# A change to a kernel

A Trainium2 kernel in raw Bass. Each change is traced through the code before it is run; then its result is given, and at the end why.

## The inputs

From the reference program:

~~~python
kernel_name = 'mk_seq_postln_d1_jaxref_r8_fe6ef7'
_drawn_inputs = setup_inputs
def setup_inputs(seed: int=0):
    np.random.seed(seed)
    _w = jnp.asarray
    def _L0_attn_setup():
        import jax, jax.numpy as jnp
        import numpy as np
        D = 128
        H = 16
        DH = D // H
        key = jax.random.key(seed)
        ks = jax.random.split(key, 7)
        s = 0.02
        return {'z': jax.random.normal(ks[0], (8, 128, D), dtype=jnp.float32), 'ln_w': jnp.ones((D,), dtype=jnp.float32), 'ln_b': jnp.zeros((D,), dtype=jnp.float32), 'W_qkv': jax.random.normal(ks[1], (D, 3 * D), dtype=jnp.float32) * s, 'b_qkv': jnp.zeros((3 * D,), dtype=jnp.float32), 'W_proj': jax.random.normal(ks[2], (D, D), dtype=jnp.float32) * s, 'b_proj': jnp.zeros((D,), dtype=jnp.float32)}
    _L0_attn_in = _L0_attn_setup()
    def _L0_ffn_setup():
        import jax, jax.numpy as jnp
        import numpy as np
        D = 128
        N_EXP = 8
        TOP_K = 1
        key = jax.random.key(seed)
        ks = jax.random.split(key, 7)
        s = 0.02
        return {'x': jax.random.normal(ks[0], (4, 256, D), jnp.float32), 'gate_w': jax.random.normal(ks[1], (D, N_EXP), jnp.float32) * s, 'gate_b': jnp.zeros((N_EXP,), jnp.float32), 'w1': jax.random.normal(ks[2], (N_EXP, D, 4 * D), jnp.float32) * s, 'b1': jnp.zeros((N_EXP, 4 * D), jnp.float32), 'w2': jax.random.normal(ks[3], (N_EXP, 4 * D, D), jnp.float32) * s, 'b2': jnp.zeros((N_EXP, D), jnp.float32)}
    _L0_ffn_in = _L0_ffn_setup()
    _d = {'L0_attn_z': _L0_attn_in['z'], 'L0_attn_ln_w': _L0_attn_in['ln_w'], 'L0_attn_ln_b': _L0_attn_in['ln_b'], 'L0_attn_W_qkv': _L0_attn_in['W_qkv'], 'L0_attn_b_qkv': _L0_attn_in['b_qkv'], 'L0_attn_W_proj': _L0_attn_in['W_proj'], 'L0_attn_b_proj': _L0_attn_in['b_proj'], 'L0_ffn_gate_w': _L0_ffn_in['gate_w'], 'L0_ffn_gate_b': _L0_ffn_in['gate_b'], 'L0_ffn_w1': _L0_ffn_in['w1'], 'L0_ffn_b1': _L0_ffn_in['b1'], 'L0_ffn_w2': _L0_ffn_in['w2'], 'L0_ffn_b2': _L0_ffn_in['b2']}
    _x0 = _d['L0_attn_z']
    _d['L0_attn_z'] = jax.random.normal(jax.random.fold_in(jax.random.key(seed), 1), (8, 512, 128), dtype=_x0.dtype)
    del _x0
    return _d
def setup_inputs(seed=0):
    import zlib
    import numpy as np
    out = dict(_drawn_inputs(seed))
    spreads = {'L0_attn_ln_w': (1.0, 0.6),
     'L0_attn_ln_b': (0.0, 0.8),
     'L0_attn_b_qkv': (0.0, 0.665),
     'L0_attn_b_proj': (0.0, 0.1),
     'L0_ffn_gate_b': (0.0, 0.5),
     'L0_ffn_b1': (0.0, 0.8),
     'L0_ffn_b2': (0.0, 0.474)}
    factors = {'L0_attn_W_qkv': 8.0,
     'L0_attn_W_proj': 4.265,
     'L0_ffn_gate_w': 3.063,
     'L0_ffn_w1': 5.991,
     'L0_ffn_w2': 5.461}
    for name, (base, spread) in spreads.items():
        noise = np.random.default_rng([zlib.crc32(name.encode()), seed]).standard_normal(out[name].shape)
        drawn = base * np.exp(spread * noise) if base else spread * noise
        out[name] = jnp.asarray(drawn.astype(out[name].dtype))
    for name, factor in factors.items():
        out[name] = (out[name] * factor).astype(out[name].dtype)
    return out
~~~

## The kernel

This version passes the check below. Parts that the changes do not touch are left out, as marked.

~~~python
import concourse.bass as bass
from concourse import mybir
from contextlib import ExitStack
F32 = mybir.dt.float32
BF16 = mybir.dt.bfloat16
I32 = mybir.dt.int32
U32 = mybir.dt.uint32
ALU = mybir.AluOpType
ACT = mybir.ActivationFunctionType
AX = mybir.AxisListType
P = 128
B, S, D = 8, 512, 128
H, DH = 16, 8
E, FF = 8, 512
QB = S // P
TILES = B * QB
GRP = 4
NG = H // GRP
UNITS = B * NG
PARTS = 3
ROWS = PARTS * PARTS * DH
KROWS = 96
HW = 32
EPS = 1e-5
SCALE = DH ** -0.5
ROW = D + 2
CAP = TILES * P + P
STEP = 8
NT = -(-(TILES + E - 1) // STEP) * STEP
GROUP = 4
# ... lines 31 to 37 left out
IN_RANGE = "the table is made of these values"
ROUND = 1.5 * 2.0 ** 23
def build(nc, z, ln_w, ln_b, w_qk, w_v, b_qk, b_v, w_proj, b_proj, gate_w, gate_b, w1, b1t, w2, b2, out):
    ctx = ExitStack()
    with ctx:
        def sb(name, shape, dt=F32):
            return ctx.enter_context(nc.sbuf_tensor(name, shape, dt))
# ... lines 45 to 48 left out
        routed = nc.dram_tensor("routed", (E * CAP, ROW), F32).ap()
        ident = sb("ident", [P, P])
        ident_b = sb("ident_b", [P, P], BF16)
        below = sb("below", [P, P], BF16)
        ones_b = sb("ones_b", [P, P], BF16)
        zero_rows = sb("zero_rows", [PARTS, S], BF16)
        one_rows = sb("one_rows", [PARTS, S], BF16)
        half = sb("half", [P, QB])
        ln_wc, ln_bc = sb("ln_wc", [P, 1]), sb("ln_bc", [P, 1])
        b_qkc = sb("b_qkc", [P, 2])
        wqk_sb = sb("wqk_sb", [P, 2 * D])
        wv_sb = sb("wv_sb", [P, D])
        bv_col = sb("bv_col", [P, 1])
        bv_rep = sb("bv_rep", [P, P])
        wp_sb = sb("wp_sb", [P, D])
        bp_sb = sb("bp_sb", [P, D])
        gw_sb = sb("gw_sb", [P, E])
        gb_sb = sb("gb_sb", [P, E])
        w1_sb = sb("w1_sb", [P, E * WCOLS])
        w2_sb = sb("w2_sb", [P, E * FC * D])
        x_sb = sb("x_sb", [P, TILES, D])
        v_all = sb("v_all", [P, TILES, D])
        mv = sb("mv", [P, TILES, 2])
        ve = sb("ve", [P, TILES])
        rstd = sb("rstd", [P, TILES])
        zstats = sb("zstats", [P, TILES, 6])
        zn = sb("zn", [P, 2, QB, D])
        znT = sb("znT", [P, 2, S])
        rest = sb("rest", [P, 2, 2, S])
        parts = sb("parts", [P, 2, 2, PARTS, S], BF16)
        qs = sb("qs", [KROWS, NG, GRP, S], BF16)
        ks = sb("ks", [KROWS, NG, GRP, S], BF16)
        vs = sb("vs", [P, NG, QB, GRP, HW])
# ... lines 82 to 86 left out
        oT = sb("oT", [P, NG, S])
# ... lines 88 to 99 left out
        onehot = sb("onehot", [P, QB, E], BF16)
        ranks = sb("ranks", [P, 2, QB, E])
        base = sb("base", [P, QB + 1, E])
# ... lines 103 to 109 stand in the diff
        pad_row = sb("pad_row", [P, ROW])
        count, tiles_of, ends0, ends1, weight_of = (sb(n, [1, E]) for n in
                                                    ("count", "tiles_of", "ends0", "ends1", "weight_of"))
        after, after_w = sb("after", [1, NT, E - 1]), sb("after_w", [1, NT, E - 1])
# ... lines 114 to 121 left out
        res = oT[:, 0:2].rearrange("p h (k d) -> p h k d", d=D)
        final = oT[:, 2:4].rearrange("p h (k d) -> p h k d", d=D)
        fstats = sb("fstats", [P, 2, GROUP, 6])
        fmean, fvar, frstd, fshift = (sb(n, [P, GROUP]) for n in ("fmean", "fvar", "frstd", "fshift"))
        res_number = sb("res_number", [P, GROUP], I32)
# ... lines 127 to 138 stand in the diff
            chosen_ok xT_ok xTc_ok mm1_ok gelu_ok mm2_ok yb_ok res_ok number_ok fstat_ok
            fmom_link frstd_ok final_ok""".split()
        sm = {n: sem(n) for n in names}
        pr = {n: [sem(f"{n}{k}") for k in range(2)] for n in
              "zn_ok zT_ok znT_ok q_ok k_ok v_ok hi_ok rest_ok mid_ok lo_ok v_all_ok".split()}
        z_in = [sem(f"z_in{b}") for b in range(B)]
        rows_in = [sem(f"rows_in{k}") for k in range(STEP)]
        loaded = [sem(f"unit_loaded{g}") for g in range(NG)]
        mrow_in = [sem(f"mrow_in{g}") for g in range(NG)]
        parts_out = [sem(f"parts_out{k}") for k in range(2)]
# ... lines 149 to 158 stand in the diff
            sq, dif, dd, both = (mom[:, k, :] for k in range(4))
            eng.tensor_tensor(sq, st[:, :, 2], st[:, :, 5], ALU.add).then_inc(sem_, 1)
            eng.tensor_tensor(dif, st[:, :, 1], st[:, :, 4], ALU.subtract).then_inc(sem_, 1)
            eng.tensor_tensor(both, st[:, :, 1], st[:, :, 4], ALU.add).then_inc(sem_, 1)
            eng.wait_ge(sem_, before + 3)
            eng.tensor_scalar(mean, both, 0.5, None, ALU.mult).then_inc(sem_, 1)
            eng.tensor_tensor(dd, dif, dif, ALU.mult).then_inc(sem_, 1)
            eng.wait_ge(sem_, before + 5)
            eng.tensor_scalar(dd, dd, 0.25, EPS, ALU.mult, ALU.add).then_inc(sem_, 1)
            eng.wait_ge(sem_, before + 6)
            eng.tensor_scalar(sq, sq, 1.0 / D, None, ALU.mult).then_inc(sem_, 1)
            eng.wait_ge(sem_, before + 7)
            eng.tensor_tensor(var, dd, sq, ALU.add).then_inc(sem_, 1)
        MOMENTS = 8
        @block.sync
        def _(sp):
# ... lines 175 to 200 stand in the diff
                                 .rearrange("o r j n -> (o r) j n")).then_inc(loaded[g], 16)
                    sp.dma_start(ks[r, g], k_parts[bass.ds(b, 1), s * DH:(s + PARTS) * DH,
                                                   GRP * g:GRP * (g + 1), :]
                                 .rearrange("o r j n -> (o r) j n")).then_inc(loaded[g], 16)
            def mrow_out(v, g):
                sp.wait_ge(sm["mrow_ok"], v + 1)
# ... lines 207 to 220 stand in the diff
            def slots(b, first, last, later, stored):
                for g in range(NG):
                    s = NG * b + g
# ... lines 224 to 235 stand in the diff
                        sp.wait_ge(sm["later_lo"], 2 * b)
                        store_parts(b + 1, 0)
            slots(0, True, False, True, False)
            w1e = w1_sb[:, :].rearrange("p (e c) -> p e c", e=E)
            sp.dma_start(w1e[:, :, 0:FF], w1.rearrange("e d f -> d e f"))\
              .then_inc(sm["moe_weights"], 16)
            sp.dma_start(w2_sb[:, :].rearrange("p (e c d) -> p (e c) d", e=E, d=D),
                         w2.rearrange("e (c f) d -> f (e c) d", f=P)).then_inc(sm["moe_weights"], 16)
            sp.dma_start(w1e[:, :, B1:B2], b1t).then_inc(sm["moe_weights"], 16)
            sp.dma_start(w1e[:, :, B2:WCOLS], b2.rearrange("(o e) d -> o e d", o=1).to_broadcast([P, E, D]))\
              .then_inc(sm["moe_weights"], 16)
            with sp.Fori(1, B - 2) as b:
                slots(b, False, False, True, True)
            slots(B - 2, False, False, False, True)
            slots(B - 1, False, True, False, False)
            def first_row(i):
                return nc.values_load(table[0:1, 0, bass.ds(i, 1)], engines=(mybir.EngineType.SP,), min_val=0,
# ... lines 253 to 260 stand in the diff
                for k in range(STEP):
                    at = first_row(STEP * (r + 1) + k)
                    sp.wait_ge(sm["fstat_ok"], STEP * r + k + 1)
                    load_rows(k, at)
            for h in range(2):
                sp.wait_ge(stored[h], 16 * NT // 2)
        @block.gpsimd
        def _(pool):
            pool.memset(ident[:, :], 0.0).then_inc(sm["ident_ok"], 1)
            pool.memset(ones_b[:, :], 1.0).then_inc(sm["ident_ok"], 1)
            pool.memset(half[:, :], -0.5)
            pool.wait_ge(sm["ident_ok"], 2)
            pool.affine_select(out=ident[:, :], in_=ident[:, :], compare_op=ALU.not_equal, fill=1.0, base=0,
# ... lines 274 to 281 stand in the diff
                pool.tensor_scalar(ve[:, r], mv[:, r, 1], EPS, None, ALU.add).then_inc(sm["ve_ok"], 1)
                pool.wait_ge(sm["ve_ok"], b + 1)
# ... lines 284 to 294 stand in the diff
                pool.iota(numbers[:, at:at + pat[0][1]], pattern=pat, base=start, channel_multiplier=ch)\
                    .then_inc(sm["consts2"], 1)
            pool.iota(token_i[:, :], pattern=[[P, QB]], base=0, channel_multiplier=1).then_inc(sm["consts2"], 1)
            pool.wait_ge(sm["consts2"], 6)
            pool.tensor_copy(numbers_f[:, :], numbers[:, :]).then_inc(sm["numbers_ok"], 1)
            pool.tensor_copy(token[:, :], token_i[:, :]).then_inc(sm["numbers_ok"], 1)
            pool.memset(pad_row[:, 0:D + 1], 0.0)
            pool.memset(pad_row[:, D + 1:ROW].bitcast(I32), FAR).then_inc(sm["numbers_ok"], 1)
            pool.wait_ge(sm["numbers_ok"], 3)
            pool.tensor_copy(base[:, QB, :], numbers_f[:, 0:E]).then_inc(sm["ranks_copied"], 1)
            pool.tensor_copy(y_sb[:, :, D + 1].bitcast(I32), token[:, :]).then_inc(sm["token_ok"], 1)
            def values(b, g):
# ... lines 307 to 313 stand in the diff
            pool.wait_ge(pr["v_all_ok"][1], 1)
            for b in range(2, B):
# ... lines 316 to 324 left out
            def twice(a):
                xb = x_sb[:, QB * (a + 2):QB * (a + 3), :]
                pool.wait_ge(sm["later_zn"], a + 1)
                pool.tensor_tensor(xb, xb, xb, ALU.add).then_inc(sm["later_twice"], 1)
                pool.wait_ge(sm["later_twice"], a + 1)
                pool.tensor_tensor(xb, xb, bp_sb[:, :].rearrange("p (o d) -> p o d", o=1)
                                   .to_broadcast([P, QB, D]), ALU.add).then_inc(sm["later_zb"], 1)
            def later_rests(a):
                for side in range(2):
                    pool.wait_ge(sm["later_hi"], 2 * a + side + 1)
# ... lines 335 to 348 left out
            def split_maxima(v):
# ... lines 350 to 356 left out
                pool.tensor_tensor(negm_r[:, :, :], m, hi, ALU.subtract).then_inc(sm["nm_link"], 1)
# ... lines 358 to 360 left out
                pool.tensor_tensor(lo, negm_r[:, :, :], mid, ALU.subtract).then_inc(sm["nm_ok"], 1)
            def norm_of(ob):
                pool.wait_ge(sm["ystat_ok"], QB * (ob + 1))
# ... lines 364 to 370 stand in the diff
                    pool.wait_ge(sm["place_link"], PL * ob + n)
                pool.wait_ge(sm["ranks_copied"], ob + 2)
                link(pool.tensor_copy(base[:, 0, :], base[:, QB, :]), 1)
                for t in range(QB):
                    link(pool.tensor_tensor(base[:, t + 1, :], base[:, t, :], ranks[:, 1, t, :], ALU.add), t + 2)
                link(pool.tensor_tensor(place[:, :, :], base[:, 0:QB, :], ranks[:, 0, :, :], ALU.add), QB + 2)
                link(pool.tensor_tensor(place[:, :, :], place[:, :, :], onehot[:, :, :], ALU.mult), QB + 3)
# ... lines 378 to 388 stand in the diff
                    .then_inc(sm["token_link"], 1)
                if nb < B - 1:
                    pool.wait_ge(sm["routed_out"], 16 * QB * nb)
                pool.wait_ge(sm["token_link"], nb)
                pool.tensor_copy(rows_of(nb)[:, :, D + 1].bitcast(I32), token[:, :]).then_inc(sm["token_ok"], 1)
            def slots(b, first, last, later):
                for g in range(NG):
                    if not (last and g == NG - 1):
                        split_maxima(NG * b + g + 1)
                    if not (first and g == 0) and not (last and g > 0):
# ... lines 399 to 405 stand in the diff
                    if g == 2:
                        if not first:
# ... lines 408 to 413 left out
                        later_lows(b)
            split_maxima(0)
# ... lines 416 to 431 stand in the diff
                moments(pool, fstats[:, h], fmean[:, :], fvar[:, :], sm["fmom_link"], (MOMENTS + 2) * n)
                pool.wait_ge(sm["fmom_link"], (MOMENTS + 2) * n + MOMENTS)
                pool.tensor_tensor(frstd[:, :], fvar[:, :], half[:, :], ALU.pow).then_inc(sm["fmom_link"], 1)
                pool.wait_ge(sm["fmom_link"], (MOMENTS + 2) * n + MOMENTS + 1)
# ... lines 436 to 443 stand in the diff
                        .then_inc(stored[h], 16)
            for n in range(NT // GROUP):
                store(n)
        @block.vector
        def _(dve):
            V = nc.vector
            def z_stats(b):
                dve.wait_ge(z_in[b], 16)
                for t in range(QB):
                    V.bn_stats(zstats[:, QB * b + t, :], x_sb[:, QB * b + t, :]).then_inc(sm["stat_link"], 1)
                dve.wait_ge(sm["stat_link"], QB * b + QB)
# ... lines 455 to 488 stand in the diff
            for b in range(2):
                xb = x_sb[:, QB * b:QB * (b + 1), :]
# ... lines 491 to 497 stand in the diff
                    dve.wait_ge(sm["nm_ok"], v - 1)
                dve.wait_ge(sm["max_ok"], n + 1)
# ... lines 500 to 502 left out
            def row_sums(ob, qb):
# ... lines 504 to 506 left out
                V.reciprocal(rec[:, :], by_head[:, :, DH]).then_inc(sm["rec_ok"], 1)
            def normalise(ob, qb):
                o = by_head
                dve.wait_ge(sm["rec_ok"], QB * ob + qb + 1)
                V.tensor_tensor(o_sb[:, qb, :].rearrange("p (h d) -> p h d", d=DH), o[:, :, 0:DH],
                                rec[:, :].rearrange("p (h o) -> p h o", o=1).to_broadcast([P, H, DH]),
                                ALU.mult).then_inc(sm["norm_ok"], 1)
# ... lines 514 to 554 left out
                V.tensor_reduce(total[:, :], ex[:, :, :], AX.X, ALU.add).then_inc(sm["total_ok"], 1)
# ... lines 556 to 560 left out
            def slots(b, first, last, later):
                for g in range(NG):
                    s = NG * b + g
                    more = not (last and g >= 2)
                    for kc in range(QB):
# ... lines 566 to 585 left out
                        if not first and (g, kc) in PROJECT_AT:
                            if PROJECT_AT[g, kc] == 0:
                                dve.wait_ge(sm["token_ok"], b)
                                dve.wait_ge(sm["later_zb"], b if not last else b - 1)
                            residual(b - 1, PROJECT_AT[g, kc], y_sb)
                    if not first and g == 3:
                        weight(b - 1, y_sb)
            for v in range(2):
# ... lines 594 to 602 stand in the diff
            slots(B - 2, False, False, False)
            slots(B - 1, False, True, False)
            ob = B - 1
# ... lines 606 to 615 left out
            def link(op):
                links[0] += 1
                op.then_inc(sm["route_link"], 1)
# ... lines 619 to 625 stand in the diff
            link(V.tensor_scalar(ends1[:, :], ends0[:, :], ROUND, None, ALU.add))
            link(V.tensor_scalar(tiles_of[:, :], ends1[:, :], -ROUND, None, ALU.add))
# ... lines 628 to 648 left out
            dve.wait_ge(sm["moe_weights"], 64)
            def choose(i, k):
                e = nc.values_load(table[0:1, 1, bass.ds(i, 1)], engines=(mybir.EngineType.DVE,), min_val=0,
                                   max_val=E - 1, skip_runtime_bounds_check_because=IN_RANGE)
                if not (isinstance(i, int) and i < GROUP):
                    dve.wait_ge(sm["gelu_ok"], i - GROUP + 1)
                    dve.wait_ge(sm["yb_ok"], i - GROUP + 1)
                V.tensor_copy(chosen[:, k % GROUP, :], w1_sb[:, bass.ds(e * WCOLS, WCOLS)])\
                 .then_inc(sm["chosen_ok"], 1)
            def add_bias(i, k, r):
                dve.wait_ge(rows_in[k], 16 * (r + 1))
                dve.wait_ge(sm["mm2_ok"], i + 1)
                V.tensor_tensor(yb[:, k % 2, :], ps[:, 4 + k % 2, 0:D], chosen[:, k % GROUP, B2:WCOLS], ALU.add)\
# ... lines 662 to 667 stand in the diff
                V.tensor_copy(res_number[:, c:c + 1], rows[:, k, D + 1:ROW].bitcast(I32)).then_inc(sm["number_ok"], 1)
                if c == GROUP - 1:
                    if not (isinstance(r, int) and r == 0):
                        dve.wait_ge(stored[h], 16 * GROUP * r)
# ... lines 672 to 674 left out
                V.bn_stats(fstats[:, h, c, :], res[:, h, c, :]).then_inc(sm["fstat_ok"], 1)
# ... lines 676 to 690 left out
            steps(NT // STEP - 1, False, True)
            add_bias(NT - 1, STEP - 1, NT // STEP - 1)
            combine(NT - 1, STEP - 1, NT // STEP - 1)
# ... lines 694 to 717 stand in the diff
                if not (isinstance(s, int) and s == 0 and kc < 2):
                    act.wait_ge(sm["pv_ok"], QB * s + kc - 1)
                k = GRP * (kc % 2) + 2 * jp
                A.activation(probs[:, k:k + 2, :], ps[:, 2 * jp:2 * jp + 2, :], ACT.Exp, scale=SCALE)\
                 .then_inc(sm["exp_ok"], 1)
            def copy_pv(s, g, b=None):
# ... lines 724 to 726 left out
                A.activation(oT[:, g, :], ps[:, 6, :], ACT.Copy).then_inc(sm["pv_copied"], 1)
            def copy_mrow(v):
                act.wait_ge(sm["mT_ok"], v + 1)
                A.activation(mrow[:, :], ps[0:PARTS * GRP, MISC, :], ACT.Copy).then_inc(sm["mrow_ok"], 1)
            def copy_oT(ob, qb):
                act.wait_ge(sm["oT_ok"], QB * ob + qb + 1)
                A.activation(oT_sb[:, :], ps[:, MISC, 0:P], ACT.Copy).then_inc(sm["oT_copied"], 1)
            def copy_x1T(ob):
                act.wait_ge(sm["x1T_ok"], ob + 1)
                A.activation(x1T[:, :], ps[:, MISC, :], ACT.Copy).then_inc(sm["x1T_copied"], 1)
# ... lines 737 to 739 left out
            def later_znT(a):
                act.wait_ge(sm["later_zT"], a + 1)
                A.activation(znT[:, 0, :], ps[:, MISC, :], ACT.Identity, bias=ln_bc[:, 0:1],
                             scale=ln_wc[:, 0:1]).then_inc(sm["later_znT"], 1)
# ... lines 744 to 797 left out
            slots(B - 2, False, False, False)
            slots(B - 1, False, True, False)
            copy_pv(UNITS - 1, NG - 1)
            for qb in range(QB):
# ... lines 802 to 807 stand in the diff
                    act.wait_ge(sm["mm1_ok"], i - 1)
                A.activation(xT[:, k % 2, :], ps[:, 0, 0:P], ACT.Copy).then_inc(sm["xTc_ok"], 1)
            def gelu(i, k):
# ... lines 811 to 813 left out
                for c in range(FC):
                    last = A.activation(hidT[:, k % 2, P * c:P * (c + 1)], ps[:, 1 + k % 2, P * c:P * (c + 1)],
                                        ACT.Gelu, bias=chosen[:, k % GROUP, B1 + c:B1 + c + 1])
                last.then_inc(sm["gelu_ok"], 1)
# ... lines 818 to 826 stand in the diff
                    if not (last and k >= STEP - 2):
# ... lines 828 to 834 stand in the diff
            copy_xT(1, 1)
            gelu(0, 0)
            steps(0, True, False)
            with act.Fori(1, NT // STEP - 1) as r:
# ... lines 839 to 842 left out
        def _(pe):
            T = nc.tensor
            pe.wait_ge(sm["ident_ok"], 5)
            for par in range(2):
                pe.wait_ge(pr["zn_ok"][par], 1)
# ... lines 848 to 859 stand in the diff
                                    wv_sb[:, :], start=True, stop=True)
                last.then_inc(pr["v_ok"][par], 1)
            pe.wait_ge(sm["bv_ok"], 1)
            T.matmul(ps[:, 0, 0:D], bv_rep[:, :], wp_sb[:, :], start=True, stop=True).then_inc(sm["bias_ok"], 1)
            for par in range(2):
# ... lines 865 to 873 stand in the diff
                    pe.wait_ge(sm["max_used"], n - 1)
                T.matmul(ps[:, 4 + qb % 2, :], qs[:, g, j, P * qb:P * (qb + 1)], ks[:, g, j, :],
# ... lines 876 to 894 left out
            def maxima_to_rows(v):
                pe.wait_ge(sm["nm_ok"], v + 1)
                for qb in range(QB):
                    last = T.matmul(ps[0:PARTS * GRP, MISC, P * qb:P * (qb + 1)],
                                    negm_p[:, qb].rearrange("p a j -> p (a j)"), ident_b[:, :],
                                    start=True, stop=True)
                last.then_inc(sm["mT_ok"], 1)
# ... lines 902 to 1016 left out
            def slots(b, first, last, later):
                for g in range(NG):
# ... lines 1019 to 1021 left out
                    if more:
                        pe.wait_ge(loaded[(g + 2) % NG], LOAD * (b + (g + 2) // NG + 1))
# ... lines 1024 to 1026 left out
                    for kc in range(QB):
# ... lines 1028 to 1037 left out
                        elif not (first and g == 0):
                            pv(s - 1, (g - 1) % NG, QB - 1)
                        ahead(kc, 3)
# ... lines 1041 to 1050 stand in the diff
            slots(B - 2, False, False, False)
            slots(B - 1, False, True, False)
            ob = B - 1
            pv(UNITS - 1, NG - 1, QB - 1)
            pe.wait_ge(sm["ranks_copied"], ob + 1)
# ... lines 1056 to 1060 left out
            pe.wait_ge(sm["y_ok"], TILES)
# ... lines 1062 to 1065 left out
            pe.wait_ge(sm["moe_weights"], 64)
            def expert_of(i):
                return nc.values_load(table[0:1, 1, bass.ds(i, 1)], engines=(mybir.EngineType.PE,), min_val=0,
                                      max_val=E - 1, skip_runtime_bounds_check_because=IN_RANGE)
# ... lines 1070 to 1136 left out
~~~

## The check

Each version is built for the chip and then run in the instruction-level simulator with its race detector on. The run must end, and the outputs must be finite and agree with the reference within bounds. A version can fail by a data race, a semaphore race, a deadlock, NaN or inf, wrong values, a read of memory that it has not written, or a refusal by the build. The simulator fills memory that was never written with NaN and refuses most reads of bytes that still belong to an earlier tile.

## Change 1, to the kernel above

~~~diff
--- before.py
+++ after.py
@@ -103,7 +103,7 @@
         place = sb("place", [P, QB, E])
         slot = sb("slot", [P, 2, QB], U32)
         token = sb("token", [P, QB])
-        pad_slot = sb("pad_slot", [P, E], U32)
+        pad_at = sb("pad_at", [1, E], I32)
         numbers = sb("numbers", [P, 2 * E + 1 + 2 * NT], I32)
         numbers_f = sb("numbers_f", [P, 2 * E + 1 + 2 * NT])
         token_i = sb("token_i", [P, QB], I32)
@@ -127,12 +127,12 @@
         out_number = sb("out_number", [P, 2, GROUP], I32)
         ps = ctx.enter_context(nc.psum_tensor("ps", [P, 8, 512], F32))
         MISC = 7
-        names = """consts consts2 weights moe_weights ident_ok stat_link stat_ok ve_ok rstd_ok ones_in bv_ok
+        names = """consts consts2 cleared qk_weights weights moe_weights ident_ok stat_link stat_ok ve_ok rstd_ok ones_in bv_ok
             bias_ok bias_added
             max_ok max_used nm_link nm_ok mT_ok mrow_ok pair_ok exp_ok vs_ok pv_ok pv_copied
             tr_ok rec_ok norm_ok oT_ok oT_copied proj_ok y_ok ystat_ok mom_link yrstd_ok x1_ok
             x1T_ok x1T_copied logits_ok lg_ok top_ok shifted_ok is_top_ok cand_ok found_ok onehot_ok ex_ok
-            total_ok weight_ok ranks_ok ranks_copied place_link token_link token_ok slot_ok pads_ok
+            total_ok weight_ok ranks_ok ranks_copied place_link token_link token_ok pads_ok pads_out
             link numbers_ok route_link table_ok routed_out
             later_zn later_twice later_zb later_zT later_znT later_q later_k later_qk_copied later_hi later_rest
             later_mid later_lo later_v
@@ -149,10 +149,16 @@
         stored = [sem(f"stored{h}") for h in range(2)]
         LOAD = 16 * 7
         STORE = 16 * 3
-        NP = 10
         block = ctx.enter_context(nc.Block())
         def rows_of(ob):
             return y_last if isinstance(ob, int) and ob == B - 1 else y_sb
+        def store_pads(eng, engine, experts):
+            eng.wait_ge(sm["pads_ok"], 1)
+            eng.wait_ge(sm["numbers_ok"], 3)
+            for e in experts:
+                at = nc.values_load(pad_at[0:1, e:e + 1], engines=(engine,), min_val=0, max_val=E * CAP - P,
+                                    skip_runtime_bounds_check_because=IN_RANGE)
+                eng.dma_start(routed[bass.ds(at, P), :], pad_row[:, :]).then_inc(sm["pads_out"], 16)
         def heads(rows_):
             return rows_[:, :].rearrange("p (o n) -> p o n", o=1).to_broadcast([PARTS, GRP, S])
         def moments(eng, st, mean, var, sem_, before):
@@ -175,26 +181,30 @@
             zt = z.rearrange("(t p) d -> p t d", p=P)
             col = lambda a: a.rearrange("(p o) -> p o", o=1)
             row = lambda a: a.rearrange("(o n) -> o n", o=1).to_broadcast([P, a.shape[0]])
-            for b in range(B):
+            def load_z(b):
                 sp.dma_start(x_sb[:, QB * b:QB * (b + 1), :], zt[:, QB * b:QB * (b + 1), :]).then_inc(z_in[b], 16)
-                if b == 1:
-                    with nc.allow_non_contiguous_dma(reason="a few columns of parameters"):
-                        for dst, src in ((ln_wc[:, :], col(ln_w)), (ln_bc[:, :], col(ln_b)),
-                                         (b_qkc[:, :], b_qk.rearrange("(s p) -> p s", p=P)),
-                                         (wqk_sb[:, :], w_qk), (wv_sb[:, :], w_v), (bv_col[:, :], col(b_v)),
-                                         (wp_sb[:, :], w_proj), (bp_sb[:, :], row(b_proj)),
-                                         (gw_sb[:, :], gate_w), (gb_sb[:, :], row(gate_b))):
-                            sp.dma_start(dst, src).then_inc(sm["weights"], 16)
+            load_z(0)
+            with nc.allow_non_contiguous_dma(reason="a few columns of parameters"):
+                for dst, src in ((ln_wc[:, :], col(ln_w)), (ln_bc[:, :], col(ln_b)),
+                                 (b_qkc[:, :], b_qk.rearrange("(s p) -> p s", p=P)), (wqk_sb[:, :], w_qk)):
+                    sp.dma_start(dst, src).then_inc(sm["qk_weights"], 16)
+                load_z(1)
+                for dst, src in ((wv_sb[:, :], w_v), (bv_col[:, :], col(b_v)), (wp_sb[:, :], w_proj),
+                                 (bp_sb[:, :], row(b_proj)), (gw_sb[:, :], gate_w), (gb_sb[:, :], row(gate_b))):
+                    sp.dma_start(dst, src).then_inc(sm["weights"], 16)
+            for b in range(2, B):
+                load_z(b)
             def store_parts(b, par):
                 sp.dma_start(q_parts[bass.ds(b, 1)].rearrange("o (t d) h n -> (o d h) t n", t=PARTS),
                              parts[:, par, 0]).then_inc(parts_out[par], 16)
                 kd = k_parts[bass.ds(b, 1)].rearrange("o (t d) h n -> (o d h) t n", t=5)
                 sp.dma_start(kd[:, 0:PARTS, :], parts[:, par, 1]).then_inc(parts_out[par], 16)
                 sp.dma_start(kd[:, PARTS:5, :], parts[:, par, 1, 0:2]).then_inc(parts_out[par], 16)
-            def load(b, g, parts_stored=None):
+            def zeros(g):
                 sp.dma_start(qs[ROWS:ROWS + PARTS, g, :, :], heads(zero_rows)).then_inc(loaded[g], 16)
-                if parts_stored is not None:
-                    parts_stored()
+            def ones(g):
+                sp.dma_start(ks[ROWS:ROWS + PARTS, g, :, :], heads(one_rows)).then_inc(sm["ones_in"], 16)
+            def load(b, g):
                 for s in range(PARTS):
                     r = slice(s * PARTS * DH, (s + 1) * PARTS * DH)
                     sp.dma_start(qs[r, g], q_parts[bass.ds(b, 1), :, GRP * g:GRP * (g + 1), :]
@@ -207,14 +217,19 @@
                 for a in range(PARTS):
                     sp.dma_start(qs[ROWS + a:ROWS + a + 1, g, :, :], mrow[GRP * a:GRP * (a + 1), :])\
                       .then_inc(mrow_in[g], 16)
-            sp.wait_ge(sm["consts"], 5)
-            for g in range(NG):
-                sp.dma_start(ks[ROWS:ROWS + PARTS, g, :, :], heads(one_rows)).then_inc(sm["ones_in"], 16)
+            sp.wait_ge(sm["consts"], 4)
+            ones(0)
+            zeros(0)
             sp.wait_ge(pr["lo_ok"][0], 2)
             store_parts(0, 0)
             sp.wait_ge(parts_out[0], STORE)
-            for g in range(3):
-                load(0, g)
+            load(0, 0)
+            sp.wait_ge(sm["cleared"], 2)
+            for g in range(1, NG):
+                ones(g)
+                if g < 3:
+                    zeros(g)
+                    load(0, g)
             sp.wait_ge(pr["lo_ok"][1], 2)
             store_parts(1, 1)
             mrow_out(0, 0)
@@ -224,12 +239,13 @@
                     if not (last and g > 0):
                         if not (first and g == 0):
                             sp.wait_ge(sm["pair_ok"], 2 * QB * s)
-                        if g == 1 and first:
-                            load(b + 1, 0, lambda: sp.wait_ge(parts_out[1], STORE))
-                        elif g == 1:
-                            load(b + 1, 0, lambda: sp.wait_ge(parts_out[0], STORE * (b + 1)))
-                        else:
-                            load(b + (g + 3) // NG, (g + 3) % NG)
+                        zeros((g + 3) % NG)
+                        if g == 1:
+                            if first:
+                                sp.wait_ge(parts_out[1], STORE)
+                            else:
+                                sp.wait_ge(parts_out[0], STORE * (b + 1))
+                        load(b + (g + 3) // NG, (g + 3) % NG)
                     if not (last and g == NG - 1):
                         mrow_out(s + 1, (g + 1) % NG)
                     if g == 0 and stored:
@@ -253,8 +269,10 @@
                                       max_val=E * CAP - P, skip_runtime_bounds_check_because=IN_RANGE)
             def load_rows(k, at):
                 sp.dma_start(rows[:, k, :], routed[bass.ds(at, P), :]).then_inc(rows_in[k], 16)
+            store_pads(sp, mybir.EngineType.SP, range(E // 2))
             sp.wait_ge(sm["table_ok"], 1)
-            sp.wait_ge(sm["routed_out"], 16 * (TILES + E))
+            sp.wait_ge(sm["routed_out"], 16 * TILES)
+            sp.wait_ge(sm["pads_out"], 16 * E)
             for k in range(STEP):
                 load_rows(k, first_row(k))
             with sp.Fori(0, NT // STEP - 1) as r:
@@ -274,8 +292,6 @@
                                pattern=[[-1, P]], channel_multiplier=1).then_inc(sm["ident_ok"], 1)
             pool.affine_select(out=below[:, :], in_=ones_b[:, :], compare_op=ALU.is_gt, fill=0.0, base=0,
                                pattern=[[1, P]], channel_multiplier=-1).then_inc(sm["ident_ok"], 1)
-            pool.wait_ge(sm["ident_ok"], 4)
-            pool.tensor_copy(ident_b[:, :], ident[:, :]).then_inc(sm["ident_ok"], 1)
             def rstd_of(b):
                 r = slice(QB * b, QB * (b + 1))
                 pool.wait_ge(sm["stat_ok"], b + 1)
@@ -284,11 +300,18 @@
                 pool.tensor_tensor(rstd[:, r], ve[:, r], half[:, :], ALU.pow).then_inc(sm["rstd_ok"], 1)
             rstd_of(0)
             rstd_of(1)
+            pool.wait_ge(sm["rstd_ok"], 2)
+            for t in (qs, ks):
+                pool.memset(t[64:KROWS, 1:NG, :, :].rearrange("p g j n -> p (g j n)").bitcast(U32), 0)\
+                    .then_inc(sm["cleared"], 1)
+            pool.wait_ge(sm["cleared"], 2)
+            pool.memset(vs[:, :, :, :, :], 0.0).then_inc(sm["cleared"], 1)
+            pool.wait_ge(sm["cleared"], 3)
+            pool.memset(vs[:, :, :, :, DH:DH + 1], 1.0).then_inc(sm["cleared"], 1)
             for side in range(2):
-                for par in range(2):
-                    pool.wait_ge(pr["mid_ok"][par], side + 1)
-                    pool.tensor_tensor(parts[:, par, side, 2], rest[:, par, side], parts[:, par, side, 1],
-                                       ALU.subtract).then_inc(pr["lo_ok"][par], 1)
+                pool.wait_ge(pr["mid_ok"][1], side + 1)
+                pool.tensor_tensor(parts[:, 1, side, 2], rest[:, 1, side], parts[:, 1, side, 1],
+                                   ALU.subtract).then_inc(pr["lo_ok"][1], 1)
             pool.memset(token[:, :], 0.0)
             for at, pat, start, ch in ((0, [[CAP, E]], 0, 0), (E, [[-1, E]], E, 0), (2 * E, [[0, 1]], 0, 1),
                                        (2 * E + 1, [[P, NT]], 0, 0), (2 * E + 1 + NT, [[1, NT]], 0, 0)):
@@ -307,7 +330,7 @@
                 src = v_all[:, QB * b:QB * (b + 1), GRP * DH * g:GRP * DH * (g + 1)]
                 pool.tensor_copy(vs[:, g, :, :, 0:DH], src.rearrange("p c (j d) -> p c j d", d=DH))\
                     .then_inc(sm["vs_ok"], 1)
-            pool.wait_ge(sm["consts"], 5)
+            pool.wait_ge(sm["cleared"], 4)
             pool.wait_ge(pr["v_all_ok"][0], 1)
             for g in range(NG):
                 values(0, g)
@@ -364,7 +387,7 @@
                 moments(pool, ystats, ymean[:, :], yvar[:, :], sm["mom_link"], MOMENTS * ob)
                 pool.wait_ge(sm["mom_link"], MOMENTS * (ob + 1))
                 pool.tensor_tensor(yrstd[:, :], yvar[:, :], half[:, :], ALU.pow).then_inc(sm["yrstd_ok"], 1)
-            def route(ob):
+            def slots_of(ob):
                 PL = QB + 7
                 def link(op, n):
                     op.then_inc(sm["place_link"], 1)
@@ -378,11 +401,13 @@
                 for n, w in ((4, 4), (5, 2), (6, 1)):
                     link(pool.tensor_tensor(place[:, :, 0:w], place[:, :, 0:w], place[:, :, w:2 * w], ALU.add),
                          QB + n)
-                link(pool.tensor_copy(slot[:, ob % 2, :], place[:, :, 0]), QB + 7)
+                link(pool.tensor_copy(slot[:, ob % 2, :], place[:, :, 0]), PL)
+            def scatter(ob):
                 pool.wait_ge(sm["weight_ok"], ob + 1)
                 pool.wait_ge(sm["x1_ok"], ob + 1)
                 for t in range(QB):
-                    pool.indirect_dma_start(routed[:, :], bass.IndirectOffsetOnAxis(ap=slot[:, ob % 2, t:t + 1], axis=0),
+                    pool.indirect_dma_start(routed[:, :],
+                                            bass.IndirectOffsetOnAxis(ap=slot[:, ob % 2, t:t + 1], axis=0),
                                             rows_of(ob)[:, t, :], None).then_inc(sm["routed_out"], 16)
             def next_numbers(nb):
                 pool.tensor_scalar(token[:, :], token[:, :], float(S), None, ALU.add)\
@@ -399,7 +424,8 @@
                         pool.wait_ge(sm["pv_ok"], QB * (NG * b + g))
                         values(b if g == 0 else b + 1, (g - 1) % NG)
                     if g == 0 and b > 1:
-                        route(b - 2)
+                        slots_of(b - 2)
+                        scatter(b - 2)
                         next_numbers(b - 1)
                     if g == 1 and later:
                         later_zn(b)
@@ -416,16 +442,12 @@
             for b in range(B):
                 slots(b, b == 0, b == B - 1, b < B - 2)
             next_numbers(B - 1)
-            route(B - 2)
+            slots_of(B - 2)
             norm_of(B - 1)
             x1_of(B - 1)
-            route(B - 1)
-            pool.tensor_scalar(pad_slot[:, :], base[:, QB, :], numbers_f[:, 2 * E:2 * E + 1], None, ALU.add)\
-                .then_inc(sm["pads_ok"], 1)
-            pool.wait_ge(sm["pads_ok"], 1)
-            for e in range(E):
-                pool.indirect_dma_start(routed[:, :], bass.IndirectOffsetOnAxis(ap=pad_slot[:, e:e + 1], axis=0),
-                                        pad_row[:, :], None).then_inc(sm["routed_out"], 16)
+            scatter(B - 2)
+            slots_of(B - 1)
+            scatter(B - 1)
             def store(n):
                 h = n % 2
                 pool.wait_ge(sm["fstat_ok"], GROUP * (n + 1))
@@ -436,8 +458,8 @@
                 pool.tensor_tensor(fshift[:, :], fmean[:, :], frstd[:, :], ALU.mult).then_inc(sm["fmom_link"], 1)
                 pool.wait_ge(sm["fmom_link"], (MOMENTS + 2) * (n + 1))
                 pool.tensor_scalar(fshift[:, :], fshift[:, :], -1.0, None, ALU.mult).then_inc(sm["frstd_ok"], 1)
-                pool.wait_ge(sm["final_ok"], n + 1)
                 for k in range(GROUP):
+                    pool.wait_ge(sm["final_ok"], GROUP * n + k + 1)
                     pool.indirect_dma_start(
                         out[:, :], bass.IndirectOffsetOnAxis(ap=out_number[:, h, k:k + 1].bitcast(U32), axis=0),
                         final[:, h, k, :], None, bounds_check=TILES * P - 1, oob_is_err=False)\
@@ -455,34 +477,36 @@
                 for t in range(QB):
                     last = V.bn_aggr(mv[:, QB * b + t, :], zstats[:, QB * b + t, :])
                 last.then_inc(sm["stat_ok"], 1)
-            def zn_of(b, k):
-                for t in range(QB):
-                    last = V.tensor_scalar(zn[:, k, t, :], x_sb[:, bass.ds(QB * b + t, 1), :]
-                                           .rearrange("p o d -> p (o d)"), mv[:, bass.ds(QB * b + t, 1), 0],
-                                           rstd[:, bass.ds(QB * b + t, 1)], ALU.subtract, ALU.mult)
+            def zn_of(b):
+                for t in range(QB):
+                    n = QB * b + t
+                    last = V.tensor_scalar(zn[:, b, t, :], x_sb[:, n, :], mv[:, n, 0:1], rstd[:, n:n + 1],
+                                           ALU.subtract, ALU.mult)
                 return last
+            V.memset(zero_rows[:, :], 0.0).then_inc(sm["consts"], 1)
+            V.memset(one_rows[:, :], 1.0).then_inc(sm["consts"], 1)
+            for t in (qs, ks):
+                V.memset(t[64:KROWS, 0, :, :].rearrange("p j n -> p (j n)").bitcast(U32), 0)\
+                 .then_inc(sm["consts"], 1)
             z_stats(0)
             z_stats(1)
-            V.memset(zero_rows[:, :], 0.0).then_inc(sm["consts"], 1)
-            V.memset(one_rows[:, :], 1.0).then_inc(sm["consts"], 1)
             for b in range(2):
                 dve.wait_ge(sm["rstd_ok"], b + 1)
-                zn_of(b, b).then_inc(pr["zn_ok"][b], 1)
-            for t in (qs, ks):
-                V.memset(t[64:KROWS, :, :, :].rearrange("p g j n -> p (g j n)").bitcast(U32), 0)\
-                 .then_inc(sm["consts"], 1)
-            dve.wait_ge(sm["weights"], 16 * NP)
+                zn_of(b).then_inc(pr["zn_ok"][b], 1)
+            dve.wait_ge(sm["weights"], 16 * 6)
             V.tensor_copy(bv_rep[:, :], bv_col[:, :].to_broadcast([P, P])).then_inc(sm["bv_ok"], 1)
-            for side, name in ((0, "q_ok"), (1, "k_ok")):
-                for par in range(2):
+            for par in range(2):
+                for side, name in ((0, "q_ok"), (1, "k_ok")):
                     dve.wait_ge(pr[name][par], 1)
                     dve.wait_ge(pr["hi_ok"][par], side + 1)
                     V.scalar_tensor_tensor(
                         out=rest[:, par, side], in0=ps[:, 2 + 2 * side + par, :], scalar=b_qkc[:, side:side + 1],
                         in1=parts[:, par, side, 0], op0=ALU.add, op1=ALU.subtract).then_inc(pr["rest_ok"][par], 1)
-            V.memset(vs[:, :, :, :, :], 0.0).then_inc(sm["link"], 1)
-            dve.wait_ge(sm["link"], 1)
-            V.memset(vs[:, :, :, :, DH:DH + 1], 1.0).then_inc(sm["consts"], 1)
+                if par == 0:
+                    for side in range(2):
+                        dve.wait_ge(pr["mid_ok"][par], side + 1)
+                        V.tensor_tensor(parts[:, par, side, 2], rest[:, par, side], parts[:, par, side, 1],
+                                        ALU.subtract).then_inc(pr["lo_ok"][par], 1)
             dve.wait_ge(sm["bias_ok"], 1)
             V.tensor_tensor(bp_sb[:, :], ps[:, 0, 0:D], bp_sb[:, :], ALU.add).then_inc(sm["bias_added"], 1)
             dve.wait_ge(sm["bias_added"], 1)
@@ -491,7 +515,8 @@
                 V.scalar_tensor_tensor(out=xb, in0=xb, scalar=2.0, in1=bp_sb[:, :]
                                        .rearrange("p (o d) -> p o d", o=1).to_broadcast([P, QB, D]),
                                        op0=ALU.mult, op1=ALU.add)
-            z_stats(2)
+            for b in range(2, B):
+                z_stats(b)
             def maximum(v, par, j, qb):
                 n = GRP * QB * v + QB * j + qb
                 if j == 0 and qb == 0 and not (isinstance(v, int) and v < 2):
@@ -594,9 +619,6 @@
                 for j in range(GRP):
                     for qb in range(QB):
                         maximum(v, v, j, qb)
-                    if (v, j) == (1, 0):
-                        for b in range(3, B):
-                            z_stats(b)
             slots(0, True, False, True)
             with dve.Fori(1, B - 2) as b:
                 slots(b, False, False, True)
@@ -619,7 +641,8 @@
                 dve.wait_ge(sm["route_link"], links[0])
             first_row = numbers_f[0:1, 2 * E + 1:2 * E + 1 + NT]
             tile_no = numbers_f[0:1, 2 * E + 1 + NT:]
-            dve.wait_ge(sm["pads_ok"], 1)
+            dve.wait_ge(sm["place_link"], (QB + 7) * (B - 1) + QB + 1)
+            V.tensor_copy(pad_at[:, :], base[0:1, QB, :]).then_inc(sm["pads_ok"], 1)
             link(V.tensor_tensor(count[:, :], base[0:1, QB, :], numbers_f[0:1, 0:E], ALU.subtract))
             c0 = count[:, :]
             link(V.tensor_scalar(ends0[:, :], c0, 1.0 / P, (P - 1) / (2.0 * P), ALU.mult, ALU.add))
@@ -662,6 +685,8 @@
                  .then_inc(sm["yb_ok"], 1)
             def combine(i, k, r):
                 h, c = k // GROUP, k % GROUP
+                if c == 0 and not (isinstance(r, int) and r == 0):
+                    dve.wait_ge(sm["final_ok"], GROUP * ((STEP // GROUP) * r + h - 1))
                 dve.wait_ge(sm["yb_ok"], i + 1)
                 V.scalar_tensor_tensor(out=res[:, h, c, :], in0=yb[:, k % 2, :], scalar=rows[:, k, D:D + 1],
                                        in1=rows[:, k, 0:D], op0=ALU.mult, op1=ALU.add).then_inc(sm["res_ok"], 1)
@@ -694,24 +719,36 @@
         @block.scalar
         def _(act):
             A = nc.scalar
-            act.wait_ge(sm["weights"], 16 * NP)
-            for par in range(2):
+            act.wait_ge(sm["ident_ok"], 4)
+            A.activation(ident_b[:, :], ident[:, :], ACT.Copy).then_inc(sm["ident_ok"], 1)
+            act.wait_ge(sm["qk_weights"], 16 * 4)
+            def first_znT(par):
                 act.wait_ge(pr["zT_ok"][par], 1)
                 A.activation(znT[:, par, :], ps[:, par, :], ACT.Identity, bias=ln_bc[:, 0:1],
                              scale=ln_wc[:, 0:1]).then_inc(pr["znT_ok"][par], 1)
-            for side, name in ((0, "q_ok"), (1, "k_ok")):
-                for par in range(2):
-                    act.wait_ge(pr[name][par], 1)
-                    A.activation(parts[:, par, side, 0], ps[:, 2 + 2 * side + par, :], ACT.Identity,
-                                 bias=b_qkc[:, side:side + 1]).then_inc(pr["hi_ok"][par], 1)
-                for par in range(2):
-                    act.wait_ge(pr["rest_ok"][par], side + 1)
-                    A.activation(parts[:, par, side, 1], rest[:, par, side], ACT.Copy)\
-                     .then_inc(pr["mid_ok"][par], 1)
-            for par in range(2):
+            def first_hi(par, side):
+                act.wait_ge(pr[("q_ok", "k_ok")[side]][par], 1)
+                A.activation(parts[:, par, side, 0], ps[:, 2 + 2 * side + par, :], ACT.Identity,
+                             bias=b_qkc[:, side:side + 1]).then_inc(pr["hi_ok"][par], 1)
+            def first_mid(par, side):
+                act.wait_ge(pr["rest_ok"][par], side + 1)
+                A.activation(parts[:, par, side, 1], rest[:, par, side], ACT.Copy).then_inc(pr["mid_ok"][par], 1)
+            def first_values(par):
                 act.wait_ge(pr["v_ok"][par], 1)
                 A.activation(v_all[:, QB * par:QB * (par + 1), :].rearrange("p c d -> p (c d)"),
                              ps[:, 6 + par, :], ACT.Copy).then_inc(pr["v_all_ok"][par], 1)
+            first_znT(0)
+            first_znT(1)
+            first_hi(0, 0)
+            first_hi(0, 1)
+            first_mid(0, 0)
+            first_mid(0, 1)
+            first_hi(1, 0)
+            first_hi(1, 1)
+            first_mid(1, 0)
+            first_mid(1, 1)
+            first_values(0)
+            first_values(1)
             def exps(s, kc, jp):
                 n = 2 * QB * s + 2 * kc + jp
                 act.wait_ge(sm["pair_ok"], n + 1)
@@ -802,6 +839,7 @@
                 copy_oT(B - 1, qb)
             copy_x1T(B - 1)
             gate_exp(B - 1)
+            store_pads(act, mybir.EngineType.Activation, range(E // 2, E))
             def copy_xT(i, k):
                 act.wait_ge(sm["xT_ok"], i + 1)
                 if not (isinstance(i, int) and i < 2):
@@ -818,9 +856,8 @@
             def finish(n, h):
                 act.wait_ge(sm["frstd_ok"], n + 1)
                 for k in range(GROUP):
-                    last = A.activation(final[:, h, k, :], res[:, h, k, :], ACT.Identity,
-                                        scale=frstd[:, k:k + 1], bias=fshift[:, k:k + 1])
-                last.then_inc(sm["final_ok"], 1)
+                    A.activation(final[:, h, k, :], res[:, h, k, :], ACT.Identity, scale=frstd[:, k:k + 1],
+                                 bias=fshift[:, k:k + 1]).then_inc(sm["final_ok"], 1)
             def steps(r, first, last):
                 for k in range(STEP):
                     i = STEP * r + k
@@ -828,7 +865,7 @@
                         copy_xT(i + 2, (k + 2) % STEP)
                     if not (last and k == STEP - 1):
                         gelu(i + 1, (k + 1) % STEP)
-                    if k % GROUP == GROUP - 2 and not (first and k < GROUP):
+                    if k % GROUP == GROUP - 1 and not (first and k < GROUP):
                         n = (STEP // GROUP) * r + k // GROUP - 1
                         finish(n, (k // GROUP - 1) % 2)
             copy_xT(0, 0)
@@ -848,12 +885,13 @@
                 for t in range(QB):
                     last = T.transpose(ps[:, par, P * t:P * (t + 1)], zn[:, par, t, :], ident[:, :])
                 last.then_inc(pr["zT_ok"][par], 1)
-            pe.wait_ge(sm["weights"], 16 * NP)
-            for side, name in ((0, "q_ok"), (1, "k_ok")):
-                for par in range(2):
-                    pe.wait_ge(pr["znT_ok"][par], 1)
+            pe.wait_ge(sm["qk_weights"], 16 * 4)
+            for par in range(2):
+                pe.wait_ge(pr["znT_ok"][par], 1)
+                for side, name in ((0, "q_ok"), (1, "k_ok")):
                     T.matmul(ps[:, 2 + 2 * side + par, :], wqk_sb[:, D * side:D * (side + 1)],
                              znT[:, par, :], start=True, stop=True).then_inc(pr[name][par], 1)
+            pe.wait_ge(sm["weights"], 16 * 6)
             for par in range(2):
                 for t in range(QB):
                     last = T.matmul(ps[:, 6 + par, P * t:P * (t + 1)], znT[:, par, P * t:P * (t + 1)],
@@ -865,9 +903,7 @@
                 pe.wait_ge(pr["rest_ok"][par], 2)
                 pe.wait_ge(pr["hi_ok"][par], 2)
                 pe.wait_ge(pr["v_all_ok"][par], 1)
-            pe.wait_ge(sm["bias_added"], 1)
-            pe.wait_ge(sm["consts"], 5)
-            pe.wait_ge(sm["ones_in"], 16 * NG)
+            pe.wait_ge(sm["consts"], 4)
             def maximum_scores(v, g, j, qb):
                 n = GRP * QB * v + QB * j + qb
                 if not (isinstance(n, int) and n < 2):
@@ -1041,10 +1077,15 @@
                         after_pv(b, g, kc, first, last, later)
             for v in range(2):
                 pe.wait_ge(loaded[v], LOAD)
+                if v == 1:
+                    pe.wait_ge(sm["cleared"], 2)
                 for j in range(GRP):
                     for qb in range(QB):
                         maximum_scores(v, v, j, qb)
-            maxima_to_rows(0)
+                    if (v, j) == (1, 0):
+                        pe.wait_ge(sm["bias_added"], 1)
+                        maxima_to_rows(0)
+            pe.wait_ge(sm["ones_in"], 16 * NG)
             slots(0, True, False, True)
             with pe.Fori(1, B - 2) as b:
                 slots(b, False, False, True)
~~~

### Trace

1. Hunks in order.
 - `pad_slot` becomes `pad_at` [1, E] I32. Semaphores `cleared`, `qk_weights` and `pads_out` are added and `slot_ok` goes. `store_pads` is new: plain DMAs into `routed` from SP and ACT.
 - SP: parameters split over `qk_weights` (4) and `weights` (6). `load` is split into `zeros` and `load`, and the loop of `ones_in` DMAs becomes `ones`. The first wait is `consts` 4, then `cleared` 2. Half of the pads go on SP.
 - Pool: the `ident_b` copy leaves. Clears of `qs`, `ks` for g=1..3 and of `vs` come in. `lo` stays for par 1 only. `route` is split into `slots_of` and `scatter`. `store` waits on `final_ok` per k.
 - DVE: `zn_of`, memsets of g=0, `lo` for par 0, all `z_stats` early, `pad_at`, and a `final_ok` wait in `combine`.
 - ACT: `ident_b`, reordered first q/k work, the other half of the pads, `finish` with one increment per k and moved to k%4==3.
 - PE: q/k order by par, `consts` 4, `cleared` 2 at v=1, `maxima_to_rows(0)` inside v=1. The `ones_in` wait moves after the first maxima.

2. Is `ident_ok` still sound? Pool gives 1 and 2 by memsets, 3 and 4 by the two selects. ACT does `act.wait_ge(sm["ident_ok"], 4)`, writes `ident_b` and makes it 5. PE waits for 5. Closed.

3. Weights: the qk group has four DMAs, and ACT and PE wait 64. The other group has six, and DVE and PE wait 96. DVE reads `b_qkc` in the `rest` op after `hi_ok`, which ACT raises after its `qk_weights` wait, so that read is ordered. `wv_sb` and `bv_rep` are read by PE after `weights` 96 and `bv_ok`.

4. First q/k chain. PE issues q0, k0, q1, k1 into banks 2, 4, 3, 5. ACT runs hi(0,0), hi(0,1), mid(0,0), mid(0,1), then par 1. DVE runs rest(0,0), rest(0,1), waits `mid_ok[0]` 1 and 2, writes the lows, then does par 1. Mid(0,0) needs only rest(0,0), already ahead of the DVE wait. Pool waits `mid_ok[1]` 1 and 2 and gives `lo_ok[1]` = 2. SP waits 2 on each. No cycle.

5. Clears. DVE clears partitions 64..95 of g=0 and `consts` reaches 4: two row memsets and two clears. Pool clears `[64:KROWS, 1:NG]`, 6144 bf16 read as 3072 uint32, contiguous and legal. SP holds the g=1.. DMAs on `cleared` 2. `vs` is cleared at 3 and its ones column at 4; `values` follow `cleared` 4. Closed.

6. Who writes `ks[72:75, 0]`, which PE reads in its first maxima? `ones(0)` is `sp.dma_start(ks[ROWS:ROWS + PARTS, g, :, :], heads(one_rows)).then_inc(sm["ones_in"], 16)`, with ROWS = 3·3·8 = 72. The read is `T.matmul(ps[:, 4 + qb % 2, :], qs[:, g, j, ...], ks[:, g, j, :],` with all KROWS = 96 partitions, so 72..74 are in it.

7. Which wait stands between them? Before the change PE had `pe.wait_ge(sm["ones_in"], 16 * NG)` before any maximum. Now PE has `consts` 4 and `pe.wait_ge(loaded[v], LOAD)`. `loaded[0]` = 112 is made of `zeros(0)` and six loads of rows 0..71; `ones(0)` is not one of them. SP itself waits on `lo_ok`, `parts_out[0]` and `cleared`, never on `ones_in`. The only remaining `ones_in` wait, 64, stands after both v loops, before `slots(0, ...)`.

8. Does the SP queue order it? `ones(0)` is issued ahead of `zeros(0)` and the loads. The Trainium skill on DMA states that completion is not FIFO per issuing engine and that only the full semaphore count, not an intermediate value, says that all data landed. `parts_out[0]` counts the increments of the stores alone. One caveat: a semaphore increment is a strongly ordered write on its SDMA engine, but the page says a later DMA may use fewer engines than an earlier one. Here `ones` has 3 partitions on its slowest dimension and the `ks` loads 24, so their engine counts differ, and relying on coverage is not a stated order. In g=0, a long time passes before the read. For v=1 the distance is shorter: `ones(1)`, `zeros(1)`, `load(0, 1)`, then PE waits `loaded[1]` 112 and `cleared` 2, and reads `ks[72:75, 1]`. `cleared` orders Pool's clear, not the DMA. The write and the read have no semaphore between them.

9. Would values suffer? `qs[72:75]` is zero for these scores by `zeros`, and `ks` there holds either the cleared 0 or 1. The product is 0 both ways. So no NaN and no wrong value; only the unordered access remains.

10. PSUM in the maxima. Scores use banks 4 and 5, after `rest_ok` 2 and `hi_ok` 2 for each par. `maxima_to_rows(0)` uses bank 7 after `v_all_ok` and `nm_ok` 1. `nm_ok` needs DVE's v=0 maxima and Pool's `split_maxima(0)`; PE issued all of v=0 before stopping, so no cycle. Bank 0 is protected by `bias_added` before the slots.

11. Routing. One `slots_of` has 11 links, and `base[:, QB]` is written by link 5. DVE waits 11·7 + 5 = 82 on `place_link`, which is that link of ob=7, then copies `pad_at`. Maximum row start is 7·4224 + 4096 = 33664 = E·CAP − P, within the tensor. Real rows lie below the pads, so the byte sets are disjoint. `scatter(6)` reads slot 0 and `y_sb`; `slots_of(7)` writes slot 1, whose reader `scatter(5)` is covered by `routed_out` 16·4·6 in `next_numbers(6)`. SP waits 16·32 on `routed_out` and 128 on `pads_out`; four and four DMAs give 128.

12. `pad_row`: its last memset brings `numbers_ok` to 3, the value both engines wait for; the first memset precedes it on Pool, over the same partitions. ACT blocks in `store_pads` on `pads_ok`, which needs Pool's `slots_of(7)` and DVE; ACT has already done `gate_exp(B - 1)`. No printed line makes either depend on later ACT work.

13. Final stage. `finish(n)` raises `final_ok` to 4(n+1). DVE at r=1, h=0 waits 4·1, finish(0); at h=1 waits 8, finish(1). Finish(1) comes at ACT's k=3 of r=1 after gelu(12), and combine(12) needs mm2(12), hence gelu(12), anyway. Pool's statistics for n=1 need `fstat_ok` 8, already given. Closed.

14. Ranking. The `ks` ones rows are met first, right at the first maxima, and nothing printed orders them. The doubt is whether the detector takes same-queue DMA issue as order; if it does, nothing else found fails. The separate queues writing `routed` are disjoint in bytes and add only a small risk. The forecast is a data race between the `ones` DMA and PE's read of `ks[72:75]`.

Verdict before the run: it fails with a data race (chance of passing: 36 in 100).

### Result

The version passed the check.

## Why change 1 passed

A near version failed with a data race:

~~~text
RaceCondition: Single-core race (core 0)
WRITE(oT) without proper synchronization with prior op READ(oT) which is Activation instruction #480, but this WRITE is only synchronized with Activation instructions through #479.
Prior Instruction I-4512 : ACT Activation wait:S[frstd_ok]>=1 out=[dt.float32@oT_set+1024:[[2048, 128], [1, 128]]] in=[dt.float32@oT_set:[[2048, 128], [1, 128]], dt.float32@fshift_set:[[4, 128], [1, 1]], dt.float32@frstd_set:[[4, 128], [1, 1]], 0] func=ActivationFunctionType.Identity  update:S[final_ok]++1
[cut]
~~~

From that version to this one:

~~~diff
--- before.py
+++ after.py
@@ -686,4 +686,6 @@
             def combine(i, k, r):
                 h, c = k // GROUP, k % GROUP
+                if c == 0 and not (isinstance(r, int) and r == 0):
+                    dve.wait_ge(sm["final_ok"], GROUP * ((STEP // GROUP) * r + h - 1))
                 dve.wait_ge(sm["yb_ok"], i + 1)
                 V.scalar_tensor_tensor(out=res[:, h, c, :], in0=yb[:, k % 2, :], scalar=rows[:, k, D:D + 1],
~~~

The easiest place to break is the reuse of `res`, which is `oT[:, 0:2]`. Change 1 moves `finish` from `k % GROUP == GROUP - 2` to `k % GROUP == GROUP - 1`. At r=0, k=7, ACT now runs gelu(8) and then finish(0). `combine(8, 0, 1)` writes `res[:, 0, 0]`. Through `yb_ok` and `mm2_ok` it depends on gelu(8), not on the finish(0) behind it. In the old position finish(0) came at k=6, before gelu(8), so that chain covered its reads.

The added line closes this: `dve.wait_ge(sm["final_ok"], GROUP * ((STEP // GROUP) * r + h - 1))`. It waits for 4 at combine(8) and 8 at combine(12), that is finish(0) and finish(1), whose four activations each add one.

The near version lacks only those two lines. Its message names a read at `oT_set`, an output at `oT_set+1024` and `frstd_ok>=1`: the k=0 activation of finish(0). Synchronisation reached only #479, likely the last activation of gelu(8). The writer is likely combine(8).

The `ones(g)` rows hold too. `zeros(g)` has the same shape, follows on the same queue and counts in `loaded[g]`. By the Trainium skill's DMA page, its strongly ordered increments land after earlier writes on the same engines. How the checker orders the pair is not printed.

On a chip. No chip run of this version is shown, and a pass in the simulator leaves that open.

The trace in hindsight. Step 8 went wrong: "relying on coverage is not a stated order". It compared `ones` only with the 24-row loads and assumed that unequal engine counts left a gap. The page's failing case is a later DMA on fewer engines than the earlier one. On the HWDGE queue the lowest-numbered k engines are used. `ones(g)` and `zeros(g)` both write `ROWS:ROWS + PARTS` through `heads(...)`, so their k is equal. `ones(g)` is issued first, and PE waits for `loaded[v]` in full at 112, which includes `zeros(g)`. Steps 9 and 14 inherit the error in calling the pair unordered; step 7's list of the waits and step 9's zero product are right.

Step 13 computed the waits 4 and 8 and noted that gelu(12) precedes finish(1), but tested only for deadlock. It never named the overwrite of `res` that the wait prevents, although the moved `finish` and the new wait are both printed.

The links and bounds of step 11 recount correctly.

To carry over. When a reader moves behind the instruction through which a later overwrite was ordered, look for a new wait on that reader's own completion. Before calling a DMA of an HWDGE queue and an engine's read of its data unordered, check whether a later DMA of that queue, fully awaited before the read, covers the same SDMA engines, since its strongly ordered increments land after the earlier data.
